# A change to a kernel

A Trainium2 kernel in raw Bass. Each change is traced through the code before it is run; then its result is given, and at the end why.

## The inputs

The reference program's inputs, by name, type and shape:

~~~text
x: float32 [1, 4096, 512]
ctx_1024: float32 [1, 3202, 512]
itok_BxS2_4_31999: int32 [1, 3202]
ctxb_2048x64: float32 [1, 3202, 64]
L0_xattn_A: float32 [64, 64]
L0_xattn_Bmat: float32 [512, 64]
L0_xattn_Cmat: float32 [64, 512]
L0_xattn_W_in: float32 [512, 512]
L0_xattn_b_in: float32 [512]
L0_xattn_W_qkv: float32 [1536, 512]
L0_xattn_b_qkv: float32 [1536]
L0_xattn_W_o: float32 [512, 512]
L0_xattn_b_o: float32 [512]
L0_xattn_W_prog: float32 [512, 64]
L0_xattn_b_prog: float32 [512]
L0_xattn_g1: float32 [512]
L0_xattn_beta1: float32 [512]
L0_xattn_g2: float32 [512]
L0_xattn_beta2: float32 [512]
~~~

## The kernel

This version passes the check below. Parts that the changes do not touch are left out, as marked.

~~~python
from contextlib import ExitStack
import concourse.bass as bass
from concourse import mybir
F32 = mybir.dt.float32
F32R = mybir.dt.float32r
I32 = mybir.dt.int32
ALU = mybir.AluOpType
ACT = mybir.ActivationFunctionType
AX_X = mybir.AxisListType.X
P = 128
T = 4096
KEYS = 3202
KT_TILES = -(-KEYS // P)
KPAD = KT_TILES * P
H = 512
FC = H // P
NH = 8
HD = H // NH
SD = 64
EPS = 1e-5
SCALE = HD ** -0.5
GT = 2
GW = GT * P
CTX_G = KPAD // GW
X_G = T // GW
NG = CTX_G + X_G
QB = 512
QT_N = QB // P
PAIRS = NH // 2
ITERS = (T // QB) * PAIRS
NP = KT_TILES // 2
UNIT_N = 2 * ITERS
PW = 2 * P
MAX_AT = [(0,), (1,), (2,), (3, 4), (5,), (6,), (7,), (8, 9), (10,), (11,), (12,), (), ()]
NM = 3 * QT_N + 1
TAIL = 3072
PIECES = [(0, 1024), (1024, 2048), (2048, 3072), (3072, KPAD)]
PAD_SCORE = -2.0 ** 100
PT_SLOTS = 4
LCH = 16
NCH = T // LCH
TOL2 = 2.0 ** -38
LN_STEPS = 14
def wait(eng, sem, value):
    if not (isinstance(value, int) and value <= 0):
        eng.wait_ge(sem, value)
def wait_apart(eng, sem, value, tick):
    wait(eng, sem, value)
    if not isinstance(value, int):
        eng.sem_inc(tick, 1)
def pt_slot(w2, s):
    return (NP * w2 + s) % PT_SLOTS
def pt_user_before(w, w2, s):
    i = NP * w2 + s
    j = i - PT_SLOTS if i >= PT_SLOTS else max(k for k in range(2 * NP) if k % PT_SLOTS == i) - 2 * NP
    return w - w2 + j // NP, j % NP
def pe_sum_index(s):
    return max(s // 2 - 1, 0)
SUMS_V = NP // 2 + 1
SUMS_G = NP // 2
def build(nc, x, ctx, ctxb, w_qkv_t, w_o_t, w_in, bmat, w_prog_t, a_t, cmat, cols, bv_rows, bo_rows,
          b_prog, k2_rows, out):
    es = ExitStack()
    with es:
        def sb(name, shape, dt=F32):
            return es.enter_context(nc.sbuf_tensor(name, shape, dt))
        def sem(name):
            return es.enter_context(nc.semaphore(name))
        q_scratch = nc.dram_tensor("q_scratch", [ITERS, P, QB], F32).ap()
        o_scratch = nc.dram_tensor("o_scratch", [ITERS, 2, P, QT_N * HD], F32).ap()
        kt = sb("kt", [P, FC * KPAD])
        big = sb("big", [P, KT_TILES * H + 3 * FC * H])
        k1 = sb("k1", [P, 2, KPAD], F32R)
        k2 = sb("k2", [HD + 2, KPAD], F32R)
        q_max = sb("q_max", [P, QB], F32R)
        q1 = sb("q1", [P, 2, QB], F32R)
        q2 = sb("q2", [HD + 2, 2, QB], F32R)
        work = sb("work", [P, 4096])
        wo_qo = sb("wo_qo", [P, FC, H])
        w_u = sb("w_u", [P, FC, SD])
        ident = sb("ident", [P, P])
        fold = sb("fold", [P, HD])
        ones = sb("ones", [P, 1])
        col = sb("col", [P, 7, FC])
        c_aug = sb("c_aug", [SD + 1, H])
        at = sb("at", [SD, SD])
# ... lines 87 to 99 left out
        ps = es.enter_context(nc.psum_tensor("ps", [P, 8, 512], F32))
        g1, be1, g2, be2, bq, bk, bin_ = (col[:, i, :] for i in range(7))
        kt4 = kt[:, :].rearrange("p (c k) -> p c k", c=FC)
        v = big[:, 0:KT_TILES * H].rearrange("p (t f) -> p t f", t=KT_TILES)
        pt = big[:, KT_TILES * H:KT_TILES * H + PT_SLOTS * 2 * QB].rearrange("p (s k) -> p s k", s=PT_SLOTS)
        sums = big[:, KT_TILES * H + PT_SLOTS * 2 * QB:].rearrange("p (e k) -> p e k", e=2)
# ... lines 106 to 119 left out
        v_head = work[:, 0:2 * KT_TILES * HD].rearrange("p (s t d) -> p s t d", s=2, t=KT_TILES)
# ... lines 121 to 137 left out
        s_steps = s_all[0:SD, :].rearrange("p (c k) -> p k c", k=LCH)
        setup_loaded = sem("setup_loaded"); w_loaded = sem("w_loaded"); wo_loaded = sem("wo_loaded")
        consts = sem("consts"); setup_mm = sem("setup_mm"); setup_ev = sem("setup_ev")
        ln_step = sem("ln_step")
        tick = sem("tick")
        xs_loaded = [sem("xs_loaded_0"), sem("xs_loaded_1")]; normed = sem("normed"); transposed = sem("transposed")
        nt_ready = sem("nt_ready"); kq_done = sem("kq_done"); kq_evac = sem("kq_evac")
        v_done = sem("v_done"); v_evac = sem("v_evac"); q_stored = [sem("q_stored_0"), sem("q_stored_1")]
        qt_loaded = sem("qt_loaded"); k2_loaded = sem("k2_loaded"); bo_loaded = sem("bo_loaded")
        q2_ones_set = sem("q2_ones_set"); k2_rows_set = sem("k2_rows_set")
        k_hi = sem("k_hi"); k_lo = sem("k_lo"); k2_ready = sem("k2_ready")
        qm_ready = sem("qm_ready"); q1_ready = sem("q1_ready"); q2_ready = sem("q2_ready")
        vh_ready = sem("vh_ready")
        max_done = sem("max_done"); max_taken = sem("max_taken"); max_ready = sem("max_ready")
        max_turned = sem("max_turned"); shift_ready = sem("shift_ready")
        scored = sem("scored"); exped = sem("exped"); pv_done = sem("pv_done")
        summed_v = sem("summed_v"); summed_g = sem("summed_g"); half_ready = sem("half_ready")
        folded = sem("folded"); rden_ready = sem("rden_ready"); o_scaled = sem("o_scaled")
        o_even_free = sem("o_even_free"); o_odd_free = sem("o_odd_free")
        og_loaded = sem("og_loaded"); x2_loaded = [sem("x2_loaded_0"), sem("x2_loaded_1")]; xb_ready = sem("xb_ready")
        o_turned = sem("o_turned"); ot_ready = sem("ot_ready"); y_done = sem("y_done")
        x1_ready = sem("x1_ready"); normed2 = sem("normed2"); n2_turned = sem("n2_turned")
        n2t_ready = sem("n2t_ready"); u_done = sem("u_done"); u_ready = sem("u_ready")
        z_done = sem("z_done"); silu_done = sem("silu_done"); st_ready = sem("st_ready")
        saved = sem("saved"); cmp_step = sem("cmp_step"); sums_done = sem("sums_done")
# ... lines 163 to 166 left out
        def b_steps(eng, front, back):
            front(0, 0, 1)
            for g in (0, 1):
                front(g + 1, (g + 1) % 2, (g + 1) // 2 + 1)
                back(g, g % 2)
            with eng.Fori(0, 5) as i:
                for s in (0, 1):
                    front(2 * i + (3 + s), (1 + s) % 2, i + (2 + s))
                    back(2 * i + (2 + s), s)
            for g in (12, 13, 14):
                front(g + 1, (g + 1) % 2, (g + 1) // 2 + 1)
                back(g, g % 2)
            with eng.Fori(0, 6) as i:
                for s in (0, 1):
                    front(2 * i + (16 + s), s, i + 9)
                    back(2 * i + (15 + s), 1 - s, i + 1, s)
            front(NG - 1, (NG - 1) % 2, (NG - 1) // 2 + 1)
            back(NG - 2, (NG - 2) % 2)
            back(NG - 1, (NG - 1) % 2)
        def x_group(g, block_half):
            return block_half or ((g - CTX_G) // 2, (g - CTX_G) % 2)
        def d_steps(eng, front, back):
            front(0, 0)
            for d in (0, 1):
                front(d + 1, (d + 1) % 2)
                back(d, d % 2)
            with eng.Fori(0, 6) as i:
                for s in (0, 1):
                    front(2 * i + (3 + s), (1 + s) % 2)
                    back(2 * i + (2 + s), s)
            front(X_G - 1, (X_G - 1) % 2)
            back(X_G - 2, (X_G - 2) % 2)
            back(X_G - 1, (X_G - 1) % 2)
        def c_steps(eng, unit):
            for hh in (0, 1):
                unit(0, hh, True, False)
            with eng.Fori(1, ITERS - 1) as it:
                for hh in (0, 1):
                    unit(it, hh, False, False)
            for hh in (0, 1):
                unit(ITERS - 1, hh, False, True)
        def ahead(it, hh, n):
            k = hh + n
            return 2 * it + k, it + k // 2, k % 2
        @block.sync
        def _(sp):
# ... lines 213 to 216 left out
            def load_ctx(g, slot):
                wait(sp, transposed, 2 * (g - 1))
                sp.dma_start(xs[:, slot], ctx.rearrange("(g t p) f -> g p t f", p=P, t=GT)[g])\
                    .then_inc(xs_loaded[slot], 16)
            def load_x(h, slot):
                wait(sp, transposed, 2 * (h + CTX_G - 1))
                sp.dma_start(xs[:, slot], x.rearrange("(g t p) f -> g p t f", p=P, t=GT)[h])\
                    .then_inc(xs_loaded[slot], 16)
            def store_q(h, blk, half):
                wait(sp, kq_evac, FC * (h + CTX_G + 1))
                dst = q_scratch.rearrange("(b c) p k -> b p c k", c=FC)[blk]
                sp.dma_start(dst[:, :, half * GW:(half + 1) * GW],
                             wo_qo[:, :, half * GW:(half + 1) * GW]).then_inc(q_stored[half], 16)
            load_ctx(0, 0)
            sp.dma_start(w3, w_qkv_t).then_inc(w_loaded, 16)
            load_ctx(1, 1)
            with sp.Fori(1, CTX_G // 2) as i:
                for s in (0, 1):
                    load_ctx(2 * i + s, s)
            load_ctx(CTX_G - 1, 0)
            for h in (0, 1, 2):
                load_x(h, (CTX_G + h) % 2)
            with sp.Fori(0, X_G // 2 - 2) as i:
                for s in (0, 1):
                    load_x(2 * i + (3 + s), s)
                    store_q(2 * i + s, i, s)
            load_x(X_G - 1, 0)
            for h in range(X_G - 4, X_G):
                store_q(h, h // 2, h % 2)
            for half in (0, 1):
                sp.wait_ge(q_stored[half], 16 * (X_G // 2))
            sp.dma_start(qt_sb, q_scratch[0]).then_inc(qt_loaded, 16)
            sp.dma_start(k2_const, k2_rows).then_inc(k2_loaded, 16)
            def store_o(it, hh):
                dst = o_scratch[it, hh]
                sp.wait_ge(o_scaled, 2 * it + hh + 1)
                sp.dma_start(dst, o_out[:, hh, :, :].rearrange("p q d -> p (q d)"))\
                    .then_inc((o_even_free, o_odd_free)[hh], 16)
            def c_unit(it, hh, first, last):
                if hh == 0:
                    if not first:
                        store_o(it - 1, 1)
                    if not last:
                        sp.wait_ge(q2_ready, 2 * it + 2)
                        sp.dma_start(qt_sb, q_scratch[it + 1]).then_inc(qt_loaded, 16)
                else:
                    store_o(it, 0)
            c_steps(sp, c_unit)
            store_o(ITERS - 1, 1)
            sp.wait_ge(o_even_free, 16 * (ITERS + 1))
            sp.wait_ge(o_odd_free, 16 * (ITERS + 1))
            sp.dma_start(wo_qo[:, :, :], w_o_t).then_inc(wo_loaded, 16)
            sp.dma_start(bo, bo_rows).then_inc(bo_loaded, 16)
            def d_load(d, blk, half):
                wait(sp, o_turned, 2 * d)
                src = o_scratch.rearrange("(b c) h p k -> b p (c h) k", c=FC)[blk]
                for t in range(GT):
                    q = half * GT + t
                    sp.dma_start(og[:, t], src[:, :, q * HD:(q + 1) * HD]).then_inc(og_loaded, 16)
                wait(sp, x1_ready, GT * (d - 1))
                sp.dma_start(xb[:, half], x.rearrange("(g t p) f -> g p t f", p=P, t=GT)[d])\
                    .then_inc(x2_loaded[half], 16)
# ... lines 279 to 283 left out
            def f_store(d):
                sp.wait_ge(f_added, GT * (d + 1))
                sp.dma_start(out.rearrange("(g t p) f -> g p t f", p=P, t=GT)[d],
                             x1[:, bass.ds(GT * d, GT), :]).then_inc(stored, 16)
            with sp.Fori(0, X_G) as d:
                f_store(d)
            sp.wait_ge(stored, 16 * X_G)
        @block.gpsimd
        def _(pool):
            nc.gpsimd.memset(ident[:, :], 0.0).then_inc(consts, 1)
            nc.gpsimd.memset(fold[:, :], 0.0).then_inc(consts, 1)
            nc.gpsimd.memset(ones[:, :], 1.0).then_inc(consts, 1)
            pool.wait_ge(consts, 3)
            nc.gpsimd.affine_select(out=ident[:, :], in_=ident[:, :], compare_op=ALU.not_equal, fill=1.0,
                                    base=0, pattern=[[-1, P]], channel_multiplier=1).then_inc(consts, 1)
            nc.gpsimd.affine_select(out=fold[:, :], in_=fold[:, :], compare_op=ALU.not_equal, fill=1.0,
                                    base=0, pattern=[[-1, HD]], channel_multiplier=1).then_inc(consts, 1)
            pool.wait_ge(consts, 5)
            nc.gpsimd.affine_select(out=fold[:, :], in_=fold[:, :], compare_op=ALU.not_equal, fill=1.0,
                                    base=-HD, pattern=[[-1, HD]], channel_multiplier=1).then_inc(consts, 1)
            pool.wait_ge(kq_done, FC * NG)
            pool.wait_ge(v_evac, GT * CTX_G)
            pool.wait_ge(k2_loaded, 16)
            pool.wait_ge(k2_rows_set, 1)
            def v_copy(v_it, hh):
                vv = v.rearrange("p t (c s d) -> p c s t d", c=FC, s=2)
                nc.gpsimd.tensor_copy(v_head[:, hh], vv[:, v_it % PAIRS, hh]).then_inc(vh_ready, 1)
            def fold_sum(w):
                pool.wait_ge(summed_g, SUMS_G * w + (SUMS_G - 1))
                nc.gpsimd.tensor_tensor(sums[:, 1, 0:QB], sums[:, 1, 0:QB], sums[:, 1, QB:], ALU.add)\
                    .then_inc(summed_g, 1)
            v_copy(0, 0)
            def c_unit(it, hh, first, last):
                w = 2 * it + hh
                if not (first and hh == 0):
                    fold_sum(w - 1)
                if not (last and hh == 1):
                    _, v_it, v_hh = ahead(it, hh, 1)
                    wait(pool, pv_done, NP * w)
                    v_copy(v_it, v_hh)
                wait(pool, folded, w)
                for s in range(3, NP, 2):
                    pool.wait_ge(exped, NP * w + (s + 1))
                    if s == 3:
                        a = pt[:, pt_slot(hh, 1)]
                    else:
                        pool.wait_ge(summed_g, SUMS_G * w + pe_sum_index(s))
                        a = sums[:, 1]
                    nc.gpsimd.tensor_tensor(sums[:, 1], a, pt[:, pt_slot(hh, s)], ALU.add).then_inc(summed_g, 1)
            c_steps(pool, c_unit)
            fold_sum(UNIT_N - 1)
            pool.wait_ge(bo_loaded, 16)
            def d_body(i, slot):
                pool.wait_ge(x2_loaded[slot], 16 * (i + 1))
                for t in range(GT):
                    ins = nc.gpsimd.tensor_tensor(xb[:, slot, t], xb[:, slot, t], bo, ALU.add)
                ins.then_inc(xb_ready, 1)
            with pool.Fori(0, X_G // 2) as i:
                for s in (0, 1):
                    d_body(i, s)
        @block.scalar
        def _(act):
            def b_front(g, slot, loads):
                wait(act, kq_done, FC * (g - 1))
                for c in range(FC):
                    if c % 2 == 0:
                        act.wait_ge(transposed, 2 * g + (c // 2 + 1))
                    nc.scalar.activation(nt[:, slot, c], ps[:, c // 2, (c % 2) * GW:(c % 2 + 1) * GW],
                                         ACT.Identity, bias=be1[:, c:c + 1], scale=g1[:, c:c + 1])\
                        .then_inc(nt_ready, 1)
            def b_back(g, slot, *block_half):
                is_ctx = isinstance(g, int) and g < CTX_G or not isinstance(g, int) and not block_half
                if not is_ctx:
                    if isinstance(g, int) and g == CTX_G:
                        act.wait_ge(v_evac, GT * CTX_G)
                    blk, half = x_group(g, block_half)
                    wait(act, q_stored[half], 16 * blk)
                for c in range(FC):
                    act.wait_ge(kq_done, FC * g + (c + 1))
                    if is_ctx:
                        dst = kt4[:, c, bass.ds(g * GW, GW)]
# ... lines 365 to 369 left out
            b_steps(act, b_front, b_back)
            def own(hh):
                return slice(HD * hh, HD * hh + HD), slice(HD * (1 - hh), HD * (1 - hh) + HD)
            def k_high(v_it, hh, p):
                a, _ = own(hh)
                c = slice(*PIECES[p])
                nc.scalar.activation(k1[a, hh, c], kt4[a, v_it % PAIRS, c], ACT.Copy).then_inc(k_hi, 1)
            def k2_high(v_it, hh, p):
                a, _ = own(hh)
                c = slice(*PIECES[p])
                nc.scalar.activation(k2[0:HD, c], kt4[a, v_it % PAIRS, c], ACT.Copy).then_inc(k2_ready, 1)
            def q_high(dst, hh, done):
                a, b = own(hh)
                nc.scalar.activation(dst[a], qt_sb[a, :], ACT.Copy)
                nc.scalar.activation(dst[b], qt_sb[a, :], ACT.Copy).then_inc(done, 1)
            def shift(v, slot):
                act.wait_ge(max_turned, v + 1)
                nc.scalar.activation(q2[HD:HD + 1, slot, :], ps[0:1, 7, :], ACT.Copy, scale=-1.0)\
                    .then_inc(shift_ready, 1)
            def take_half(w):
                act.wait_ge(pv_done, NP * (w + 1))
                wait(act, folded, w)
                nc.scalar.activation(o_half[:, :], ps[:, 6, :], ACT.Copy).then_inc(half_ready, 1)
            def exp_pair(it, hh, s, first):
                w = 2 * it + hh
                act.wait_ge(scored, NP * w + (s + 1))
                if not (first and NP * hh + s < PT_SLOTS):
                    w_b, s_b = pt_user_before(w, hh, s)
                    act.wait_ge(pv_done, NP * w_b + (s_b + 1))
                    if s_b % 2:
                        act.wait_ge(summed_g, SUMS_G * w_b + (pe_sum_index(s_b) + 1))
                    else:
                        act.wait_ge(summed_v, SUMS_V * w_b + (pe_sum_index(s_b) + 1))
                b = 2 * ((NP * hh + s) % 2)
                nc.scalar.activation(pt[:, pt_slot(hh, s)], ps[:, b:b + 2, :].rearrange("p a b -> p (a b)"),
# ... lines 405 to 408 left out
            for p in range(4):
                k_high(0, 0, p)
            act.wait_ge(k2_loaded, 16)
            act.wait_ge(kq_done, FC * NG)
            nc.scalar.activation(k2[HD:HD + 2, :], k2_const, ACT.Copy).then_inc(k2_rows_set, 1)
            for p in range(3):
                k2_high(0, 0, p)
# ... lines 416 to 420 left out
            shift(0, 0)
            def c_unit(it, hh, first, last):
                w = 2 * it + hh
                w1, it1, hh1 = ahead(it, hh, 1)
                w2, it2, hh2 = ahead(it, hh, 2)
                next1 = not (last and hh == 1)
                next2 = not last
                for s in range(NP):
                    if s == NP - 1 and next1:
                        shift(w1, hh1)
                    exp_pair(it, hh, s, first)
                    if s == 0:
                        if not (first and hh == 0):
                            take_half(w - 1)
                        k2_high(it, hh, 3)
                        if next1:
                            k_high(it1, hh1, 3)
                    if s == 1 and next1:
                        act.wait_ge(qt_loaded, 16 * (it1 + 1))
                        q_high(q1[:, hh1], hh1, q1_ready)
                    for p, (s_k, s_k2) in enumerate(((5, 6), (9, 10), (12, 12))):
                        if s == s_k and next2:
                            k_high(it2, hh2, p)
                        if s == s_k2 and next1:
                            k2_high(it1, hh1, p)
                    if s == 11 and next2:
                        act.wait_ge(max_done, NM * (w1 + 1))
                        act.wait_ge(qt_loaded, 16 * (it2 + 1))
                        q_high(q_max[:, :], hh2, qm_ready)
            c_steps(act, c_unit)
            take_half(UNIT_N - 1)
            def d_front(d, slot):
                wait(act, y_done, GT * (d - 1))
                for k in range(2):
                    act.wait_ge(o_turned, 2 * d + (k + 1))
                    nc.scalar.activation(ot[:, slot, 2 * k:2 * k + 2].rearrange("p c k -> p (c k)"),
                                         ps[:, k, :], ACT.Copy).then_inc(ot_ready, 1)
            def d_back(d, slot):
                wait(act, u_done, d - 1)
                for c in range(FC):
                    if c % 2 == 0:
                        act.wait_ge(n2_turned, 2 * d + (c // 2 + 1))
                    nc.scalar.activation(nt[:, slot, c], ps[:, 4 + c // 2, (c % 2) * GW:(c % 2 + 1) * GW],
                                         ACT.Identity, bias=be2[:, c:c + 1], scale=g2[:, c:c + 1])\
                        .then_inc(n2t_ready, 1)
                act.wait_ge(u_done, d + 1)
                nc.scalar.activation(u_all[:, bass.ds(d * GW, GW)], ps[0:SD, 6, 0:GW], ACT.Identity,
                                     bias=cu[:, 0:1]).then_inc(u_ready, 1)
            d_steps(act, d_front, d_back)
            def scan_steps(first, keep):
                with act.Fori(0, LCH // 2) as i:
                    for s in (0, 1):
                        n = 2 * i + (first + s)
                        act.wait_ge(z_done, n + 1)
                        nc.scalar.activation(sg[:, s], ps[0:SD, s, 0:NCH], ACT.Silu).then_inc(silu_done, 1)
                        if keep:
                            act.wait_ge(st_ready, n + 3)
                            nc.scalar.activation(s_steps[:, 2 * i + s, :], st[:, 1 - s], ACT.Copy)\
                                .then_inc(saved, 1)
# ... lines 480 to 494 left out
            def f_stage(d, slot):
                wait(act, f_done, GT * (d - 1))
                nc.scalar.activation(stage[:, slot], s_all[:, bass.ds(d * GW, GW)], ACT.Copy)\
                    .then_inc(staged, 1)
# ... lines 499 to 504 left out
        def _(dve):
            def layernorm(n, src, dst, dst_free, done):
                step = [LN_STEPS * n, 0]
                def link(ins):
                    step[1] += 1
                    ins.then_inc(ln_step, 1)
                    wait_apart(dve, ln_step, step[0] + step[1], tick)
# ... lines 512 to 530 left out
                for t in range(GT):
                    ins = nc.vector.tensor_scalar(dst(t), src(t), mv[:, t, 0:1], ya[:, t:t + 1],
                                                  ALU.subtract, ALU.mult)
                ins.then_inc(done, 1)
            dve.wait_ge(setup_mm, 3)
# ... lines 536 to 540 left out
            dve.wait_ge(setup_mm, 4)
            nc.vector.tensor_tensor(c_aug[SD:SD + 1, :], ps[0:1, 3, :], bp, ALU.add)\
                .then_inc(setup_ev, 1)
            def b_front(g, slot, loads):
                wait_apart(dve, xs_loaded[slot], 16 * loads, tick)
                layernorm(g, lambda t: xs[:, slot, t, :], lambda t: xs[:, slot, t, :], lambda: None, normed)
            def b_back(g, slot, *block_half):
                if isinstance(g, int) and g >= CTX_G or block_half:
                    return
                for t in range(GT):
                    dve.wait_ge(v_done, GT * g + (t + 1))
                    nc.vector.tensor_tensor(v[:, GT * g + t, :], ps[:, 6 + t, :], bv, ALU.add)\
                        .then_inc(v_evac, 1)
            b_steps(dve, b_front, b_back)
            def own(hh):
                return slice(HD * hh, HD * hh + HD), slice(HD * (1 - hh), HD * (1 - hh) + HD)
            def k_low(v, v_it, hh, p):
                a, b = own(hh)
                c = slice(*PIECES[p])
                dve.wait_ge(k_hi, 4 * v + (p + 1))
                nc.vector.tensor_tensor(k1[b, hh, c], kt4[a, v_it % PAIRS, c], k1[a, hh, c].bitcast(F32),
                                        ALU.subtract).then_inc(k_lo, 1)
            def q_low(v, hh):
                a, _ = own(hh)
                dve.wait_ge(q1_ready, v + 1)
                nc.vector.tensor_tensor(q2[0:HD, hh, :], qt_sb[a, :], q1[a, hh, :].bitcast(F32),
                                        ALU.subtract).then_inc(q2_ready, 1)
            def take_max(v, m):
                dve.wait_ge(max_done, NM * v + (m + 1))
                if m < NM - 1:
                    nc.vector.tensor_reduce(mx_part[:, m % QT_N, m // QT_N:m // QT_N + 1],
                                            ps[:, 4:6, :].rearrange("p a b -> p (a b)"), AX_X, ALU.max)\
                        .then_inc(max_taken, 1)
                else:
                    n = KEYS - TAIL
                    nc.vector.tensor_reduce(mx_part[:, 0:2, 3], ps[:, 4, 0:2 * n].rearrange("p (q k) -> p q k", q=2),
                                            AX_X, ALU.max)
                    nc.vector.tensor_reduce(mx_part[:, 2:4, 3], ps[:, 5, 0:2 * n].rearrange("p (q k) -> p q k", q=2),
                                            AX_X, ALU.max).then_inc(max_taken, 1)
            def row_max(v):
                dve.wait_ge(max_taken, NM * (v + 1))
                nc.vector.tensor_reduce(mx[:, :], mx_part[:, :, :], AX_X, ALU.max).then_inc(max_ready, 1)
            def fold_sum(w):
                dve.wait_ge(summed_v, SUMS_V * w + (SUMS_V - 1))
                nc.vector.tensor_tensor(sums[:, 0, 0:QB], sums[:, 0, 0:QB], sums[:, 0, QB:], ALU.add)\
                    .then_inc(summed_v, 1)
            def add_pair(w, hh, s):
                dve.wait_ge(exped, NP * w + (s + 1))
                if s == 2:
                    wait(dve, folded, w)
                    a = pt[:, pt_slot(hh, 0)]
                else:
                    dve.wait_ge(summed_v, SUMS_V * w + pe_sum_index(s))
                    a = sums[:, 0]
                nc.vector.tensor_tensor(sums[:, 0], a, pt[:, pt_slot(hh, s)], ALU.add).then_inc(summed_v, 1)
            for free in (o_even_free, o_odd_free):
                dve.sem_inc(free, 16)
            def scale_out(w, w_it, hh):
                dve.wait_ge(folded, w + 1)
                nc.vector.reciprocal(rden[:, :], ps[:, 7, QT_N * HD:QT_N * HD + QT_N]).then_inc(rden_ready, 1)
                dve.wait_ge(rden_ready, w + 1)
                wait(dve, (o_even_free, o_odd_free)[hh], 16 * (w_it + 1))
                nc.vector.tensor_tensor(o_out[:, hh], ps[:, 7, 0:QT_N * HD].rearrange("p (q d) -> p q d", q=QT_N),
                                        rden[:, :].rearrange("p (q o) -> p q o", o=1).to_broadcast([P, QT_N, HD]),
                                        ALU.mult).then_inc(o_scaled, 1)
            nc.vector.memset(q2[HD:HD + 2, :, :].bitcast(F32), 1.0).then_inc(q2_ones_set, 1)
            for p in range(4):
                k_low(0, 0, 0, p)
            for m in range(NM):
                take_max(0, m)
            row_max(0)
            q_low(0, 0)
            for p in range(3):
                k_low(1, 0, 1, p)
            def c_unit(it, hh, first, last):
                w = 2 * it + hh
                w1, it1, hh1 = ahead(it, hh, 1)
                w2, it2, hh2 = ahead(it, hh, 2)
                next1 = not (last and hh == 1)
                next2 = not last
                before = not (first and hh == 0)
                _, it_b, hh_b = ahead(it, hh, -1)
                for s in range(NP):
                    if next1:
                        for m in MAX_AT[s]:
                            take_max(w1, m)
                    if s == 0:
                        if before:
                            add_pair(w - 1, hh_b, NP - 1)
                            fold_sum(w - 1)
                        if next1:
                            k_low(w1, it1, hh1, 3)
                    if s == 2 and next1:
                        q_low(w1, hh1)
                    if s == 3 and before:
                        scale_out(w - 1, it_b, hh_b)
                    if s >= 3 and s % 2:
                        add_pair(w, hh, s - 1)
                    for p, s_k in enumerate((6, 10, 12)):
                        if s == s_k and next2:
                            k_low(w2, it2, hh2, p)
                    if s == 11 and next1:
                        row_max(w1)
            c_steps(dve, c_unit)
            add_pair(UNIT_N - 1, 1, NP - 1)
            fold_sum(UNIT_N - 1)
            scale_out(UNIT_N - 1, ITERS - 1, 1)
            def d_front(d, slot):
                dve.wait_ge(xb_ready, d + 1)
                for t in range(GT):
                    dve.wait_ge(y_done, GT * d + (t + 1))
                    nc.vector.tensor_tensor(x1[:, GT * d + t, :], ps[:, 2 + t, :], xb[:, slot, t], ALU.add)\
                        .then_inc(x1_ready, 1)
                wait_apart(dve, x1_ready, GT * (d + 1), tick)
                layernorm(d + NG, lambda t: x1[:, GT * d + t, :], lambda t: xn[:, t, :],
                          lambda: wait(dve, n2_turned, 2 * d), normed2)
            d_steps(dve, d_front, lambda d, slot: None)
# ... lines 658 to 660 left out
            def scan_steps(first):
                with dve.Fori(0, LCH // 2) as i:
                    for s in (0, 1):
                        n = 2 * i + (first + s)
                        dve.wait_ge(silu_done, n + 1)
                        if first:
                            wait(dve, saved, 2 * i + s) if s else None
                        nc.vector.tensor_tensor(st[:, 1 - s], sg[:, s], u_steps[:, 2 * i + s, :], ALU.add)\
                            .then_inc(st_ready, 1)
            scan_steps(0)
# ... lines 671 to 676 left out
            dve.wait_ge(st_ready, 2 * LCH + 2)
            nc.vector.tensor_tensor(diff, st[:, 0], end1, ALU.subtract).then_inc(cmp_step, 1)
            dve.wait_ge(cmp_step, 2)
            nc.vector.tensor_tensor(sq[:, 0], diff, diff, ALU.mult)
# ... lines 681 to 684 left out
            nc.vector.scalar_tensor_tensor(out=lhs_row, in0=e_row, scalar=-TOL2, in1=ps[0:1, 2, 0:NCH],
                                           op0=ALU.mult, op1=ALU.add).then_inc(cmp_step, 1)
            dve.wait_ge(cmp_step, 5)
            nc.vector.tensor_scalar(ok_row, lhs_row, 0.0, None, ALU.is_le).then_inc(cmp_step, 1)
# ... lines 689 to 694 left out
            with dve.If(good == 0):
                dve.wait_ge(saved, LCH)
                nc.vector.memset(st[:, 0, 0:1], 0.0).then_inc(seq_st, 1)
                with dve.Fori(0, T // 2) as i:
                    for s in (0, 1):
                        n = 2 * i + s
                        dve.wait_ge(seq_silu, n + 1)
                        nc.vector.tensor_tensor(st[:, 1 - s, 0:1], sg[:, s, 0:1], u_all[:, bass.ds(n, 1)],
                                                ALU.add).then_inc(seq_st, 1)
            def f_add(d, slot):
                for t in range(GT):
                    dve.wait_ge(f_done, GT * d + (t + 1))
                    nc.vector.tensor_tensor(x1[:, GT * d + t, :], ps[:, 4 + 2 * slot + t, :],
                                            x1[:, GT * d + t, :], ALU.add).then_inc(f_added, 1)
            with dve.Fori(0, X_G // 2) as i:
                for s in (0, 1):
                    f_add(2 * i + s, s)
        @block.tensor
        def _(pe):
# ... lines 714 to 727 left out
            pe.wait_ge(setup_ev, 3)
            mm(ps[0:1, 3, :], mean[:, :], wp_sb, start=True, stop=True).then_inc(setup_mm, 1)
            pe.wait_ge(setup_ev, 4)
            def b_front(g, slot, loads):
                pe.wait_ge(normed, g + 1)
                wait(pe, nt_ready, FC * g)
                for c in range(FC):
                    for t in range(GT):
                        ins = nc.tensor.transpose(ps[:, c // 2, (c % 2) * GW + t * P:(c % 2) * GW + (t + 1) * P],
                                                  xs[:, slot, t, c * P:(c + 1) * P], ident[:, :])
                    if c % 2:
                        ins.then_inc(transposed, 1)
            def b_back(g, slot, *block_half):
# ... lines 741 to 744 left out
                if is_ctx:
                    for t in range(GT):
                        wait(pe, v_evac, GT * (g - 1) + (t + 1))
                        for k in range(FC):
                            ins = mm(ps[:, 6 + t, :], nt[:, slot, k, t * P:(t + 1) * P], w3[:, 2, k, :],
                                     start=(k == 0), stop=(k == FC - 1))
                        ins.then_inc(v_done, 1)
                for c in range(FC):
                    wait(pe, kq_evac, FC * (g - 1) + (c + 1))
                    for k in range(FC):
                        ins = mm(ps[:, 2 + c, 0:GW], w3[:, 1 if is_ctx else 0, k, c * P:(c + 1) * P],
                                 nt[:, slot, k, :], start=(k == 0), stop=(k == FC - 1))
                    ins.then_inc(kq_done, 1)
            b_steps(pe, b_front, b_back)
            def maxima(v, hh, m):
                if m % QT_N == 0:
                    pe.wait_ge(k_lo, 4 * v + (m // QT_N + 1))
                if m == 0:
                    pe.wait_ge(qm_ready, v + 1)
                wait(pe, max_taken, NM * v + m)
                if m < NM - 1:
                    a, q = 1024 * (m // QT_N), m % QT_N
                    for o in (0, 1):
                        ins = mm(ps[:, 4 + o, :], q_max[:, q * P:(q + 1) * P],
                                 k1[:, hh, a + 512 * o:a + 512 * (o + 1)], start=True, stop=True)
                else:
                    n = KEYS - TAIL
                    for q in range(QT_N):
                        ins = mm(ps[:, 4 + q // 2, (q % 2) * n:(q % 2 + 1) * n], q_max[:, q * P:(q + 1) * P],
                                 k1[:, hh, TAIL:KEYS], start=True, stop=True)
                ins.then_inc(max_done, 1)
            def turn_max(v):
                pe.wait_ge(max_ready, v + 1)
                wait(pe, o_scaled, v - 1)
                for q in range(QT_N):
                    ins = nc.tensor.transpose(ps[0:1, 7, q * P:(q + 1) * P], mx[:, q:q + 1], ident[:, :])
                ins.then_inc(max_turned, 1)
            def scores(w, hh, s):
                for p, s_p in enumerate((0, 4, 8, 12)):
                    if s == s_p:
                        pe.wait_ge(k2_ready, 4 * w + (p + 1))
                if s == 0:
                    pe.wait_ge(q1_ready, w + 1)
                    pe.wait_ge(q2_ready, w + 1)
                    pe.wait_ge(shift_ready, w + 1)
                wait(pe, exped, NP * w + (s - 1))
                b = 2 * ((NP * hh + s) % 2)
                for i in (0, 1):
                    k = slice((2 * s + i) * P, (2 * s + i + 1) * P)
                    mm(ps[:, b + i, :], k1[:, hh, k], q1[:, hh, :], start=True, stop=False)
                    ins = mm(ps[:, b + i, :], k2[:, k], q2[:, hh, :], start=False, stop=True)
                ins.then_inc(scored, 1)
            def pv(w, hh, s):
                if s == 0:
                    pe.wait_ge(vh_ready, w + 1)
                    wait(pe, half_ready, w)
                pe.wait_ge(exped, NP * w + (s + 1))
                for i in (0, 1):
                    r = HD * i
                    ins = mm(ps[r:r + HD, 6, :], v_head[:, hh, 2 * s + i, :],
                             pt[:, pt_slot(hh, s), i * QB:(i + 1) * QB], start=(s == 0), stop=(s == NP - 1))
                ins.then_inc(pv_done, 1)
            def fold_out(w):
                pe.wait_ge(half_ready, w + 1)
                pe.wait_ge(summed_v, SUMS_V * (w + 1))
                pe.wait_ge(summed_g, SUMS_G * (w + 1))
                wait(pe, o_scaled, w)
                for q in range(QT_N):
                    for e in (0, 1):
                        mm(ps[:, 7, QT_N * HD + q:QT_N * HD + q + 1], sums[:, e, q * P:(q + 1) * P],
                           ones[:, :], start=(e == 0), stop=(e == 1))
                for q in range(QT_N):
                    ins = mm(ps[:, 7, q * HD:(q + 1) * HD], o_half[:, q * P:(q + 1) * P], fold[:, :],
                             start=True, stop=True)
                ins.then_inc(folded, 1)
            pe.wait_ge(kq_evac, FC * NG)
            pe.wait_ge(v_evac, GT * CTX_G)
            for m in range(NM):
                maxima(0, 0, m)
            turn_max(0)
            def c_unit(it, hh, first, last):
                w = 2 * it + hh
                w1, it1, hh1 = ahead(it, hh, 1)
                next1 = not (last and hh == 1)
                before = not (first and hh == 0)
                for s in range(NP):
                    if s == NP - 1 and next1:
                        turn_max(w1)
                    scores(w, hh, s)
                    if next1:
                        for m in MAX_AT[s][:1]:
                            maxima(w1, hh1, m)
                    if s > 0:
                        pv(w, hh, s - 1)
                    elif before:
                        pv(w - 1, 1 - hh, NP - 1)
                    if next1:
                        for m in MAX_AT[s][1:]:
                            maxima(w1, hh1, m)
                    if s == 2 and before:
                        fold_out(w - 1)
            c_steps(pe, c_unit)
            pv(UNIT_N - 1, 1, NP - 1)
            fold_out(UNIT_N - 1)
            def d_front(d, slot):
                pe.wait_ge(og_loaded, 16 * GT * (d + 1))
                wait(pe, ot_ready, 2 * d)
                for c in range(FC):
                    for t in range(GT):
                        ins = nc.tensor.transpose(ps[:, c // 2, (c % 2) * GW + t * P:(c % 2) * GW + (t + 1) * P],
                                                  work[:, t * H + c * P:t * H + (c + 1) * P], ident[:, :])
                    if c % 2:
                        ins.then_inc(o_turned, 1)
                pe.wait_ge(ot_ready, 2 * (d + 1))
                for t in range(GT):
                    wait(pe, x1_ready, GT * (d - 1) + (t + 1))
                    for k in range(FC):
                        ins = mm(ps[:, 2 + t, :], ot[:, slot, k, t * P:(t + 1) * P], wo_qo[:, k, :],
                                 start=(k == 0), stop=(k == FC - 1))
                    ins.then_inc(y_done, 1)
# ... lines 865 to 880 left out
            pe.wait_ge(wo_loaded, 16)
            pe.wait_ge(o_scaled, UNIT_N)
            d_steps(pe, d_front, d_back)
            def scan_steps(first):
                with pe.Fori(0, LCH // 2) as i:
                    for s in (0, 1):
                        n = 2 * i + (first + s)
                        wait_apart(pe, st_ready, n + (2 if first else 1), tick)
                        mm(ps[0:SD, s, 0:NCH], at[:, :], st[:, s], start=True, stop=True).then_inc(z_done, 1)
            scan_steps(0)
            scan_steps(LCH)
# ... lines 892 to 897 left out
            with pe.If(good == 0):
                with pe.Fori(0, T // 2) as i:
                    for s in (0, 1):
                        wait_apart(pe, seq_st, 2 * i + (s + 1), tick)
                        mm(ps[0:SD, s, 0:1], at[:, :], st[:, s, 0:1], start=True, stop=True).then_inc(seq_z, 1)
            def f_mm(d, slot):
                pe.wait_ge(staged, d + 1)
                for t in range(GT):
                    wait(pe, f_added, GT * (d - 2) + (t + 1))
                    mm(ps[:, 4 + 2 * slot + t, :], stage[:, slot, t * P:(t + 1) * P], c_aug[:, :],
                       start=True, stop=True).then_inc(f_done, 1)
            for s in (0, 1):
                f_mm(s, s)
# ... lines 911 to 913 left out
def kernel(**inputs):
# ... lines 915 to 918 left out
    def column(a):
        return a.reshape(FC, P).T
    def padded(a):
        return np.concatenate([a, np.zeros((KPAD - KEYS, a.shape[1]), a.dtype)], axis=0)
# ... lines 923 to 944 left out
    args = [nc.dram_tensor(k, list(a.shape), mybir.dt.from_np(a.dtype), kind="ExternalInput").ap()
            for k, a in arrays.items()]
    out = nc.dram_tensor("out", [T, H], F32, kind="ExternalOutput").ap()
# ... lines 948 to 951 left out
~~~

## The check

Each version is built for the chip and then run in the instruction-level simulator with its race detector on. The run must end, and the outputs must be finite and agree with the reference within bounds. A version can fail by a data race, a semaphore race, a deadlock, NaN or inf, wrong values, a read of memory that it has not written, or a refusal by the build. The simulator fills memory that was never written with NaN and refuses most reads of bytes that still belong to an earlier tile.

## Change 1, to the kernel above

~~~diff
--- before.py
+++ after.py
@@ -57,7 +57,7 @@
 def pe_sum_index(s):
     return max(s // 2 - 1, 0)
 SUMS_V = NP // 2 + 1
-SUMS_G = NP // 2
+SUMS_G = NP // 2 + 1
 def build(nc, x, ctx, ctxb, w_qkv_t, w_o_t, w_in, bmat, w_prog_t, a_t, cmat, cols, bv_rows, bo_rows,
           b_prog, k2_rows, out):
     es = ExitStack()
@@ -147,7 +147,7 @@
         q2_ones_set = sem("q2_ones_set"); k2_rows_set = sem("k2_rows_set")
         k_hi = sem("k_hi"); k_lo = sem("k_lo"); k2_ready = sem("k2_ready")
         qm_ready = sem("qm_ready"); q1_ready = sem("q1_ready"); q2_ready = sem("q2_ready")
-        vh_ready = sem("vh_ready")
+        v_even_loaded = sem("v_even_loaded"); v_odd_loaded = sem("v_odd_loaded")
         max_done = sem("max_done"); max_taken = sem("max_taken"); max_ready = sem("max_ready")
         max_turned = sem("max_turned"); shift_ready = sem("shift_ready")
         scored = sem("scored"); exped = sem("exped"); pv_done = sem("pv_done")
@@ -247,12 +247,18 @@
                 sp.wait_ge(q_stored[half], 16 * (X_G // 2))
             sp.dma_start(qt_sb, q_scratch[0]).then_inc(qt_loaded, 16)
             sp.dma_start(k2_const, k2_rows).then_inc(k2_loaded, 16)
+            def v_copy(w, it, hh):
+                wait(sp, pv_done, NP * (w - 1))
+                vv = v.rearrange("p t (c s d) -> p c s t d", c=FC, s=2)
+                sp.dma_start(v_head[:, hh], vv[:, it % PAIRS, hh]).then_inc((v_even_loaded, v_odd_loaded)[hh], 16)
             def store_o(it, hh):
                 dst = o_scratch[it, hh]
                 sp.wait_ge(o_scaled, 2 * it + hh + 1)
                 sp.dma_start(dst, o_out[:, hh, :, :].rearrange("p q d -> p (q d)"))\
                     .then_inc((o_even_free, o_odd_free)[hh], 16)
             def c_unit(it, hh, first, last):
+                if not (last and hh == 1):
+                    v_copy(*ahead(it, hh, 1))
                 if hh == 0:
                     if not first:
                         store_o(it - 1, 1)
@@ -261,6 +267,8 @@
                         sp.dma_start(qt_sb, q_scratch[it + 1]).then_inc(qt_loaded, 16)
                 else:
                     store_o(it, 0)
+            sp.wait_ge(k2_rows_set, 1)
+            v_copy(0, 0, 0)
             c_steps(sp, c_unit)
             store_o(ITERS - 1, 1)
             sp.wait_ge(o_even_free, 16 * (ITERS + 1))
@@ -301,37 +309,50 @@
             pool.wait_ge(consts, 5)
             nc.gpsimd.affine_select(out=fold[:, :], in_=fold[:, :], compare_op=ALU.not_equal, fill=1.0,
                                     base=-HD, pattern=[[-1, HD]], channel_multiplier=1).then_inc(consts, 1)
-            pool.wait_ge(kq_done, FC * NG)
-            pool.wait_ge(v_evac, GT * CTX_G)
-            pool.wait_ge(k2_loaded, 16)
-            pool.wait_ge(k2_rows_set, 1)
-            def v_copy(v_it, hh):
-                vv = v.rearrange("p t (c s d) -> p c s t d", c=FC, s=2)
-                nc.gpsimd.tensor_copy(v_head[:, hh], vv[:, v_it % PAIRS, hh]).then_inc(vh_ready, 1)
-            def fold_sum(w):
-                pool.wait_ge(summed_g, SUMS_G * w + (SUMS_G - 1))
+            def k_low(v, v_it, hh, p, own_sums):
+                a, b = slice(HD * hh, HD * hh + HD), slice(HD * (1 - hh), HD * (1 - hh) + HD)
+                c = slice(*PIECES[p])
+                wait(pool, summed_g, own_sums)
+                pool.wait_ge(k_hi, 4 * v + (p + 1))
+                nc.gpsimd.tensor_tensor(k1[b, hh, c], kt4[a, v_it % PAIRS, c], k1[a, hh, c].bitcast(F32),
+                                        ALU.subtract).then_inc(k_lo, 1)
+                pool.wait_ge(k_lo, 4 * v + (p + 1))
+            def fold_halves(w):
+                pool.wait_ge(summed_g, SUMS_G * w + (SUMS_G - 2))
                 nc.gpsimd.tensor_tensor(sums[:, 1, 0:QB], sums[:, 1, 0:QB], sums[:, 1, QB:], ALU.add)\
                     .then_inc(summed_g, 1)
-            v_copy(0, 0)
+            def take_sums(w):
+                pool.wait_ge(summed_v, SUMS_V * (w + 1))
+                pool.wait_ge(summed_g, SUMS_G * w + (SUMS_G - 1))
+                nc.gpsimd.tensor_tensor(sums[:, 1, 0:QB], sums[:, 1, 0:QB], sums[:, 0, 0:QB], ALU.add)\
+                    .then_inc(summed_g, 1)
+            for p in range(4):
+                k_low(0, 0, 0, p, 0)
+            for p in range(2):
+                k_low(1, 0, 1, p, 0)
             def c_unit(it, hh, first, last):
                 w = 2 * it + hh
+                w1, it1, hh1 = ahead(it, hh, 1)
+                w2, it2, hh2 = ahead(it, hh, 2)
                 if not (first and hh == 0):
-                    fold_sum(w - 1)
+                    take_sums(w - 1)
                 if not (last and hh == 1):
-                    _, v_it, v_hh = ahead(it, hh, 1)
-                    wait(pool, pv_done, NP * w)
-                    v_copy(v_it, v_hh)
-                wait(pool, folded, w)
+                    k_low(w1, it1, hh1, 2, SUMS_G * w)
+                    k_low(w1, it1, hh1, 3, SUMS_G * w)
                 for s in range(3, NP, 2):
                     pool.wait_ge(exped, NP * w + (s + 1))
                     if s == 3:
+                        wait(pool, folded, w)
                         a = pt[:, pt_slot(hh, 1)]
                     else:
                         pool.wait_ge(summed_g, SUMS_G * w + pe_sum_index(s))
                         a = sums[:, 1]
                     nc.gpsimd.tensor_tensor(sums[:, 1], a, pt[:, pt_slot(hh, s)], ALU.add).then_inc(summed_g, 1)
+                    if s in (5, 9) and not last:
+                        k_low(w2, it2, hh2, (s - 5) // 4, SUMS_G * w + (pe_sum_index(s) + 1))
+                fold_halves(w)
             c_steps(pool, c_unit)
-            fold_sum(UNIT_N - 1)
+            take_sums(UNIT_N - 1)
             pool.wait_ge(bo_loaded, 16)
             def d_body(i, slot):
                 pool.wait_ge(x2_loaded[slot], 16 * (i + 1))
@@ -554,12 +575,6 @@
             b_steps(dve, b_front, b_back)
             def own(hh):
                 return slice(HD * hh, HD * hh + HD), slice(HD * (1 - hh), HD * (1 - hh) + HD)
-            def k_low(v, v_it, hh, p):
-                a, b = own(hh)
-                c = slice(*PIECES[p])
-                dve.wait_ge(k_hi, 4 * v + (p + 1))
-                nc.vector.tensor_tensor(k1[b, hh, c], kt4[a, v_it % PAIRS, c], k1[a, hh, c].bitcast(F32),
-                                        ALU.subtract).then_inc(k_lo, 1)
             def q_low(v, hh):
                 a, _ = own(hh)
                 dve.wait_ge(q1_ready, v + 1)
@@ -587,7 +602,7 @@
             def add_pair(w, hh, s):
                 dve.wait_ge(exped, NP * w + (s + 1))
                 if s == 2:
-                    wait(dve, folded, w)
+                    wait(dve, summed_g, SUMS_G * w)
                     a = pt[:, pt_slot(hh, 0)]
                 else:
                     dve.wait_ge(summed_v, SUMS_V * w + pe_sum_index(s))
@@ -604,20 +619,14 @@
                                         rden[:, :].rearrange("p (q o) -> p q o", o=1).to_broadcast([P, QT_N, HD]),
                                         ALU.mult).then_inc(o_scaled, 1)
             nc.vector.memset(q2[HD:HD + 2, :, :].bitcast(F32), 1.0).then_inc(q2_ones_set, 1)
-            for p in range(4):
-                k_low(0, 0, 0, p)
             for m in range(NM):
                 take_max(0, m)
             row_max(0)
             q_low(0, 0)
-            for p in range(3):
-                k_low(1, 0, 1, p)
             def c_unit(it, hh, first, last):
                 w = 2 * it + hh
                 w1, it1, hh1 = ahead(it, hh, 1)
-                w2, it2, hh2 = ahead(it, hh, 2)
                 next1 = not (last and hh == 1)
-                next2 = not last
                 before = not (first and hh == 0)
                 _, it_b, hh_b = ahead(it, hh, -1)
                 for s in range(NP):
@@ -628,17 +637,12 @@
                         if before:
                             add_pair(w - 1, hh_b, NP - 1)
                             fold_sum(w - 1)
-                        if next1:
-                            k_low(w1, it1, hh1, 3)
                     if s == 2 and next1:
                         q_low(w1, hh1)
-                    if s == 3 and before:
+                    if s == 4 and before:
                         scale_out(w - 1, it_b, hh_b)
                     if s >= 3 and s % 2:
                         add_pair(w, hh, s - 1)
-                    for p, s_k in enumerate((6, 10, 12)):
-                        if s == s_k and next2:
-                            k_low(w2, it2, hh2, p)
                     if s == 11 and next1:
                         row_max(w1)
             c_steps(dve, c_unit)
@@ -794,9 +798,9 @@
                     mm(ps[:, b + i, :], k1[:, hh, k], q1[:, hh, :], start=True, stop=False)
                     ins = mm(ps[:, b + i, :], k2[:, k], q2[:, hh, :], start=False, stop=True)
                 ins.then_inc(scored, 1)
-            def pv(w, hh, s):
+            def pv(w, w_it, hh, s):
                 if s == 0:
-                    pe.wait_ge(vh_ready, w + 1)
+                    pe.wait_ge((v_even_loaded, v_odd_loaded)[hh], 16 * (w_it + 1))
                     wait(pe, half_ready, w)
                 pe.wait_ge(exped, NP * w + (s + 1))
                 for i in (0, 1):
@@ -806,13 +810,11 @@
                 ins.then_inc(pv_done, 1)
             def fold_out(w):
                 pe.wait_ge(half_ready, w + 1)
-                pe.wait_ge(summed_v, SUMS_V * (w + 1))
                 pe.wait_ge(summed_g, SUMS_G * (w + 1))
                 wait(pe, o_scaled, w)
                 for q in range(QT_N):
-                    for e in (0, 1):
-                        mm(ps[:, 7, QT_N * HD + q:QT_N * HD + q + 1], sums[:, e, q * P:(q + 1) * P],
-                           ones[:, :], start=(e == 0), stop=(e == 1))
+                    mm(ps[:, 7, QT_N * HD + q:QT_N * HD + q + 1], sums[:, 1, q * P:(q + 1) * P],
+                       ones[:, :], start=True, stop=True)
                 for q in range(QT_N):
                     ins = mm(ps[:, 7, q * HD:(q + 1) * HD], o_half[:, q * P:(q + 1) * P], fold[:, :],
                              start=True, stop=True)
@@ -835,16 +837,16 @@
                         for m in MAX_AT[s][:1]:
                             maxima(w1, hh1, m)
                     if s > 0:
-                        pv(w, hh, s - 1)
+                        pv(w, it, hh, s - 1)
                     elif before:
-                        pv(w - 1, 1 - hh, NP - 1)
+                        pv(w - 1, ahead(it, hh, -1)[1], 1 - hh, NP - 1)
                     if next1:
                         for m in MAX_AT[s][1:]:
                             maxima(w1, hh1, m)
-                    if s == 2 and before:
+                    if s == 3 and before:
                         fold_out(w - 1)
             c_steps(pe, c_unit)
-            pv(UNIT_N - 1, 1, NP - 1)
+            pv(UNIT_N - 1, ITERS - 1, 1, NP - 1)
             fold_out(UNIT_N - 1)
             def d_front(d, slot):
                 pe.wait_ge(og_loaded, 16 * GT * (d + 1))
~~~

### Trace

1. Hunks in order.
- `SUMS_G` goes from 6 to 7 (NP = 13, SUMS_V = 7, ITERS = 32, UNIT_N = 64).
- `vh_ready` is replaced by `v_even_loaded` and `v_odd_loaded`.
- SP gains `v_copy`, a DMA from `v` to `v_head`, at the head of each unit but the last, plus a prologue copy after `k2_rows_set`.
- Pool loses four startup waits and `v_copy`. It gains `k_low`, `fold_halves` and `take_sums`, and its `folded` wait moves inside s == 3.
- DVE loses `k_low`. Its first add waits on `summed_g`, and `scale_out` moves to s == 4.
- PE: `pv` takes `w_it` and waits on the load semaphores. `fold_out` reads only `sums[:, 1]` and moves to s == 3.

2. Does `SUMS_G` match the increments? Pool adds at s = 3, 5, 7, 9, 11, which is five. `fold_halves` and `take_sums` make seven. `fold_halves(w)` waits for 7w + 5 and `take_sums(w)` for 7w + 6, each the value left by its predecessor. On DVE the adds are s = 2, 4, ..., 12 and one fold, 7 as before. For the adds, s = 5 waits for 7w + 1 and s = 11 for 7w + 4; both are right.

3. ACT's slot reuse also uses `SUMS_G`. For unit hh = 0, s = 0, the earlier user is s = 11 of w-1, so the wait is 7(w-1) + 5, Pool's fifth add. For s = 5 the user is s = 1, so the wait is 7w + 1, Pool's s == 3 add, which reads slots 1 and 3. For s = 9 the user is s = 5, wait 7w + 2. The values still name the right additions.

4. Who protects `sums[:, 0]`? The new reader is `take_sums(w-1)`, after `summed_v` 7w, hence after the DVE fold. The next writer is `add_pair(w, hh, 2)` with `wait(dve, summed_g, SUMS_G * w)`, a value reached only when `take_sums(w-1)` has completed. PE no longer reads half 0. `sums[:, 1]` is read by `fold_out(w-1)` after 7w, and Pool overwrites it only after `wait(pool, folded, w)`. Both halves are closed.

5. `v_head` now has a DMA writer. `ahead` returns (w1, it1, hh1), which matches `v_copy(w, it, hh)`. In unit w = 5 (it 2, hh 1) it gives (6, 3, 0): SP waits for `pv_done` 65, so units 0 to 4 are finished, and slot 0 was last read by unit 4. PE then waits for `v_even_loaded` 64 = 16 * (3 + 1), after copies for it = 0, 1, 2, 3. Unit 0 waits for 16 and unit 63 for `v_odd_loaded` 512. Only s = 0 uses `w_it`, so the argument of the s = 12 call has no effect.

6. Can two DMAs in flight fill one of these counts? The Trainium skill (DMA: Bandwidth & Descriptors) warns that two DMAs sharing one semaphore can satisfy a wait early. The next copy of the same parity is issued after `pv_done` for the whole unit that consumed the preceding one, and that unit's `pv` began after the full count. There is never more than one in flight per semaphore.

7. Is the first copy ordered after the writes of `v`, and after the old use of `work`? Pool's waits on `kq_done`, `v_evac` and `k2_loaded` went. SP waits for `k2_rows_set`, which ACT raises after `act.wait_ge(k2_loaded, 16)` and `act.wait_ge(kq_done, FC * NG)`. ACT has also run `back(13, 1)` from the static range (12, 13, 14), where g == CTX_G gives `act.wait_ge(v_evac, GT * CTX_G)`. All four conditions reach SP through ACT. `k2_const` has then been read too.

8. The DMA operands: `vv[:, it % PAIRS, hh]` is [128, 26, 64], with partitions in dim 0, row step 512 and a contiguous last dim. The destination is [128, 26, 64], both F32, SBUF to SBUF, HWDGE, no cast. There are 3328 runs over 16 engines, 208 each, far below 65,535. SP already uses a register offset into SBUF in `f_store`.

9. `k_low` on Pool: do the high pieces exist, in order? ACT's sequence in unit w is w1 piece 3 at s = 0, then w2 pieces 0, 1, 2 at s = 5, 9, 12. Pool does w1 pieces 2 and 3 at the head, then w2 pieces 0 and 1 at s = 5 and 9. `k_lo` thus rises 4*w1+3, 4*w1+4, 4*w2+1, 4*w2+2, exactly the trailing waits. The prologue gives 1 to 6. ACT's prologue for unit 1 is partly left out, but the old DVE prologue needed the same `k_hi` values up to 7. In the last iteration `not last` removes w2, and unit 62 still makes pieces 2 and 3 for 63.

10. May the write of `k1[b, hh, c]` meet a reader? Piece 0 covers s = 0 to 3, and ACT issues its replacement after `scored` for s = 5; piece 1 (s 4 to 7) after s = 9; piece 2 (s 8 to 11) after s = 12; piece 3 in the next unit. Pool writes after `k_hi`, so after those reads. Earlier maxima on the in-order PE are covered too. `kt4` is written by ACT before `k_hi`.

11. Operands of `k_low`: all SBUF, both inputs start at partition a, the output at b, 64 apart. The Trainium skill gives each Q7 core its own 16 partitions, and for consecutive Pool instructions requires a semaphore wait where a different core reads the result. Here the `summed_g` wait and the trailing `k_lo` wait stand around each call. It states no rule on output start offset versus input for this engine; this remains the least supported point for the build.

12. Do the added waits close a cycle? Unit w:
- PE s = 0 runs `pv(w-1, 12)`, which frees ACT's `take_half(w-1)`, and then `k_high` piece 3.
- DVE s = 0 takes maximum 0, which needs piece 0 of w1, made in unit w-1 (or the prologue), then adds and folds w-1.
- That frees `take_sums(w-1)`; Pool then makes pieces 2 and 3.
- PE s = 3 needs `exped` only up to 13w + 3, maxima 3 and 4 (piece 1, already made), then `fold_out(w-1)` with `half_ready` w and `summed_g` 7w.
- Pool's s = 3 add then has `folded` w; ACT's exp 5 waits for it and is issued later.
- ACT's exp 4 needs DVE's add of s = 2, which needs no fold from PE.
No cycle.

13. Later points: Pool at s = 5 waits for `k_hi` of piece 0, which ACT issues after exp 5, itself needing only 7w + 1. At s = 9 ACT's exp 9 needs 7w + 2, already given. PE's maximum 8 at s = 7 needs piece 2, made at the head.

14. `scale_out(w-1)` at s = 4 follows `fold_out` at PE's s = 3; DVE's maximum 5 before it needs PE `scores(4)`, needing `exped` 13w + 3. `turn_max(w1)` at s = 12 needs `o_scaled` w, given at s = 4. Bank 7 was read by `shift` before `scores(w, 0)`, so before the later fold. SP's `store_o` waits for `o_scaled` w after its copy, and the query load still gets `q2_ready` from DVE s = 2.

15. Tail: DVE adds and folds unit 63, Pool's `take_sums(63)` reaches 448, PE folds, DVE scales. The denominator matmul over one combined 512-column half, `start=True, stop=True`, gives the same sum as the two-step accumulation.

16. Forecast: a pass. The riskiest new access is the DMA write of `v_head` together with its read of `v`. `pv_done` and `pe.wait_ge((v_even_loaded, v_odd_loaded)[hh], 16 * (w_it + 1))` close it per unit, and `sp.wait_ge(k2_rows_set, 1)` closes it for the first. What remains is the partition shift on Pool.

Verdict before the run: it passes the check (chance of passing: 83 in 100).

### Result

The version passed the check.

## Why change 1 passed

A near version failed with a data race:

~~~text
RaceCondition: Serialization hazard (Pool instruction with Q7 core 0 reading SBUF partitions 64-79 then Pool instruction with Q7 core 4 reading SBUF partitions 64-79): the earlier instruction is Pool instruction #19 and engine Pool is only synchronized with Pool instructions through #16 when the current instruction issues; two Q7 cores both reading, or both writing, the same 16 SBUF partitions at the same time can corrupt data and hang the Pool engine (seen on trn2 hardware). Make the Pool engine wait for the earlier instruction's completion before it issues the current one.
Earlier instruction:
[cut]
~~~

From that version to this one:

~~~diff
--- before.py
+++ after.py
@@ -310,10 +310,12 @@
             nc.gpsimd.affine_select(out=fold[:, :], in_=fold[:, :], compare_op=ALU.not_equal, fill=1.0,
                                     base=-HD, pattern=[[-1, HD]], channel_multiplier=1).then_inc(consts, 1)
-            def k_low(v, v_it, hh, p):
+            def k_low(v, v_it, hh, p, own_sums):
                 a, b = slice(HD * hh, HD * hh + HD), slice(HD * (1 - hh), HD * (1 - hh) + HD)
                 c = slice(*PIECES[p])
+                wait(pool, summed_g, own_sums)
                 pool.wait_ge(k_hi, 4 * v + (p + 1))
                 nc.gpsimd.tensor_tensor(k1[b, hh, c], kt4[a, v_it % PAIRS, c], k1[a, hh, c].bitcast(F32),
                                         ALU.subtract).then_inc(k_lo, 1)
+                pool.wait_ge(k_lo, 4 * v + (p + 1))
             def fold_halves(w):
                 pool.wait_ge(summed_g, SUMS_G * w + (SUMS_G - 2))
@@ -326,7 +328,7 @@
                     .then_inc(summed_g, 1)
             for p in range(4):
-                k_low(0, 0, 0, p)
+                k_low(0, 0, 0, p, 0)
             for p in range(2):
-                k_low(1, 0, 1, p)
+                k_low(1, 0, 1, p, 0)
             def c_unit(it, hh, first, last):
                 w = 2 * it + hh
@@ -336,6 +338,6 @@
                     take_sums(w - 1)
                 if not (last and hh == 1):
-                    k_low(w1, it1, hh1, 2)
-                    k_low(w1, it1, hh1, 3)
+                    k_low(w1, it1, hh1, 2, SUMS_G * w)
+                    k_low(w1, it1, hh1, 3, SUMS_G * w)
                 for s in range(3, NP, 2):
                     pool.wait_ge(exped, NP * w + (s + 1))
@@ -348,5 +350,5 @@
                     nc.gpsimd.tensor_tensor(sums[:, 1], a, pt[:, pt_slot(hh, s)], ALU.add).then_inc(summed_g, 1)
                     if s in (5, 9) and not last:
-                        k_low(w2, it2, hh2, (s - 5) // 4)
+                        k_low(w2, it2, hh2, (s - 5) // 4, SUMS_G * w + (pe_sum_index(s) + 1))
                 fold_halves(w)
             c_steps(pool, c_unit)
~~~

The weak place is Pool's queue in attention, where half-height and full-height instructions now mix. By the settled rule, cores count from the operand's start partition. `k_low` with hh = 1 reads `kt4[a]` and `k1[a]` from partition 64, so core 0 reads 64-79. A 128-partition `sums` addition reads 64-79 with core 4. With hh = 0 the mismatch is on the output, which starts at 64.

The message states the deciding rule: two Q7 cores both reading, or both writing, the same 16 partitions need a completion wait between them. The near version lacked that wait. Its "core 0 ... then core 4" pair is likely a `k_low` for unit 1 followed by the s == 3 addition; the message names neither line.

`pool.wait_ge(k_lo, 4 * v + (p + 1))` after each call closes that order, since `k_lo` has exactly that many increments by then. The reverse order is closed by `wait(pool, summed_g, own_sums)`:
- 7w at the unit head, after `take_sums(w - 1)`
- 7w + 2 after the s = 5 addition
- 7w + 4 after the s = 9 addition

Removing only one of the two waits was not run.

The trace in hindsight. Step 11 came nearest: it named both waits, but tied them to reading a result, not to two cores on the same 16 partitions, and left the offset as a doubt.

False in step 11: "stand around each call". The leading wait is skipped when `own_sums` is 0, in eight calls: six in the prologue and two at the head of unit 0. False in step 12: "maxima 3 and 4 (piece 1, already made)"; maximum 3 uses piece 0, only 4 uses piece 1.

Step 9 rested partly on left-out lines for ACT's prologue. The pass settles that the build accepts the 64-partition offset between input and output and that the simulator's detector is satisfied. A chip run is not run.

To carry over. When work on half the partitions moves to Pool beside full-height instructions, count the Q7 cores from each operand's start partition and check for a completion wait in both orders, for read against read and write against write too.
